# A change to a kernel

A Trainium2 kernel in raw Bass. Each change is traced through the code before it is run; then its result is given, and at the end why.

## The inputs

From the reference program:

~~~python
kernel_name = 'mk_seq_postln_d2_jaxref_r8_17c5dd'
~~~

The reference program's inputs, by name, type and shape:

~~~text
L0_attn_x: float32 [4, 512, 128]
L0_attn_Wq: float32 [128, 128]
L0_attn_bq: float32 [128]
L0_attn_Wk: float32 [128, 32]
L0_attn_bk: float32 [32]
L0_attn_Wv: float32 [128, 32]
L0_attn_bv: float32 [32]
L0_attn_ln_g: float32 [128]
L0_attn_ln_b: float32 [128]
L0_attn_Wo: float32 [128, 128]
L0_attn_bo: float32 [128]
L0_ffn_gate_w: float32 [8, 128]
L0_ffn_w1: float32 [8, 128, 704]
L0_ffn_w2: float32 [8, 704, 128]
L0_ffn_w3: float32 [8, 128, 704]
L1_attn_Wq: float32 [128, 64]
L1_attn_Wk: float32 [128, 64]
L1_attn_Wv: float32 [128, 128]
L1_ffn_W1: float32 [128, 512]
L1_ffn_b1: float32 [512]
L1_ffn_quantum_phases: float32 [512]
L1_ffn_quantum_weights_real: float32 [512]
L1_ffn_quantum_weights_imag: float32 [512]
L1_ffn_W2: float32 [512, 128]
L1_ffn_b2: float32 [128]
~~~

## The kernel

This version passes the check below. Parts that the changes do not touch are left out, as marked.

~~~python
from contextlib import ExitStack
import numpy as np
import concourse.bass as bass
from concourse import mybir
FP32 = mybir.dt.float32
FP32R = mybir.dt.float32r
BF16 = mybir.dt.bfloat16
I32 = mybir.dt.int32
ALU = mybir.AluOpType
ACT = mybir.ActivationFunctionType
AX = mybir.AxisListType
P = 128
B, S, D = 4, 512, 128
NT = S // P
H, G, HD = 4, 4, 8
NH = H * G
KV = H * HD
PARTS = 3
TERMS = PARTS * PARTS
ROWS = 96
E, FF0 = 4, 704
FULL = FF0 // P
TAIL = FF0 - FULL * P
NM = E * FF0 // P
DQ = 64
FF1 = 512
NF = FF1 // P
EPS = 1e-5
NEG = -1e30
SCALE0 = float(HD) ** -0.5
SCALE1 = float(DQ) ** -0.5
TWO_PI = 2.0 * np.pi
PI_C1 = 6.28125
PI_C2 = float(np.float32(TWO_PI - PI_C1))
TURN = float(np.nextafter(np.float32(TWO_PI), np.float32(0)))
ROUND = 1.5 * 2.0 ** 23
RSQRT_SEED = float(0x5F3759DF)
MAX_GROUPS = [(qt, h0, hn) for qt, hn in ((0, 4), (1, 2), (2, 1), (3, 1)) for h0 in range(0, NH, 2 * hn)]
UNITS = [[(0, h, 0, 0), (3, h, 512, 384), (1, h, 640, 128)] for h in range(H)]
UNITS.append([(2, h, 256 * h, 256) for h in range(H)])
NU = len(UNITS)
PLACE = {(kb, h): (u, col, q0) for u, unit in enumerate(UNITS) for kb, h, col, q0 in unit}
DOWN_BANKS = (5, 6, 7, 4)
W1_BANKS = [(0, 2, 7, 4)[m % 4] for m in range(NM)]
W3_BANKS = [(1, 3)[m % 2] if m < 4 else (3, 6, 1)[m % 3] for m in range(NM)]
W1_BEFORE = [max([k for k in range(m) if W1_BANKS[k] == W1_BANKS[m]], default=None) for m in range(NM)]
W3_BEFORE = [max([k for k in range(m) if W3_BANKS[k] == W3_BANKS[m]], default=None) for m in range(NM)]
GROUPS1 = [(0, 2), (2, 1), (3, 1)]
NB1 = len(GROUPS1)
EXPERT_TILES = [[FULL * e + j for j in range(FULL)] + [E * FULL + e // 2] for e in range(E)]
W_TURNS = 10
N_FRONT = 35
N_BACK = 51
X1, S1, T1, V1, A1 = (6, 8, 10), (11, 12, 17), (14, 15, 19), (15, 16), (12, 13, 18)
FILL = (8, 3, 4, 6)
DOWN_PIECES = NT * E * 2
DOWN_EARLY = 21
LN_STAGES = 12
X3_EARLY = 3
OUT_AT = 14
N_VEC = 4 * NF + E + 4
def tiles_of(dst, src):
    pairs = [(dst[:, 0:E * FULL, :].rearrange("p (e n) c -> p e (n c)", e=E), src[:, :, 0:FULL * P])]
    for m in range(E // 2):
        pairs.append((dst[:, E * FULL + m, :].rearrange("p (e c) -> p e c", e=2),
                      src[:, 2 * m:2 * m + 2, FULL * P:FF0]))
    return pairs
class Chain:
    def __init__(self, eng, sem, per):
        self.eng, self.sem, self.per = eng, sem, per
    def begin(self, b):
        self.base, self.n = b * self.per, 0
    def mark(self, ins):
        self.n += 1
        ins.then_inc(self.sem, 1)
    def wait(self):
        self.eng.wait_ge(self.sem, self.base + self.n)
    def link(self, ins):
        self.mark(ins)
        self.wait()
    def end(self):
        assert self.n == self.per, (self.n, self.per)
def build(nc, x, Wq0, bq0, Wk0, bk0, Wv0, bv0, ln_g, ln_b, Wo0, bo0, gate_w, w1, w2, w3,
          Wq1, Wk1, Wv1, fW1, fb1, theta, w_real, w_imag, fW2, fb2, out):
    ctx = ExitStack()
    with ctx:
        def sb(name, shape, dt=FP32):
            return ctx.enter_context(nc.sbuf_tensor(name, shape, dt))
        def sem(name):
            return ctx.enter_context(nc.semaphore(name))
        ident = sb("ident", [P, P])
        ident_h = sb("ident_h", [P, P], BF16)
        future_h = sb("future_h", [P, 4, P], BF16)
        before = sb("before", [P, E, E])
# ... lines 95 to 150 left out
        res = sb("res", [P, NT, D])
# ... lines 152 to 154 left out
        v1 = four[:, 1, :].rearrange("p (t d) -> p t d", t=NT)
        ang = four
        ang_n = sb("ang_n", [P, S])
        prob1 = (four[:, 2, :], ang_n[:], four[:, 2, :])
        probT1 = (four[:, 3, :], four[:, 0, :], four[:, 3, :])
# ... lines 160 to 163 left out
        nmax1 = sb("nmax1", [P, 2, NT])
# ... lines 165 to 173 left out
        ps = ctx.enter_context(nc.psum_tensor("ps", [P, 8, 512], FP32))
        q_scr = nc.dram_tensor("q_scr", (PARTS, HD, NH, S), BF16, kind="Internal").ap()
        k_scr = nc.dram_tensor("k_scr", (PARTS, HD, H, S), BF16, kind="Internal").ap()
# ... lines 177 to 223 left out
        pe_down = sem("pe_down")
# ... lines 225 to 241 left out
        dve_v1 = sem("dve_v1")
        dve_q1 = sem("dve_q1")
        dve_k1 = sem("dve_k1")
        dve_m1 = sem("dve_m1")
        dve_pT = sem("dve_pT")
        dve_r3 = sem("dve_r3")
        dve_x3 = sem("dve_x3")
        dve_x3lo = sem("dve_x3lo")
        dve_ang = sem("dve_ang")
        dve_act = sem("dve_act")
        dve_y = sem("dve_y")
        ch1 = sem("ch1")
        NG = len(MAX_GROUPS)
        NQ = G * NU
        block = ctx.enter_context(nc.Block())
        x_v = x.rearrange("b (t p) d -> b p t d", p=P)
        out_v = out.rearrange("b (t p) d -> b p t d", p=P)
        def row(ap, n):
            return ap.rearrange("(a n) -> a n", a=1).to_broadcast([P, n])
        N_FIRST, N_SMALL = 13, 10
        Z_DOWN, Z_CONST = 2, 8
        def first(b):
            return isinstance(b, int) and b == 0
        @block.sync
        def _(sp):
            def load(dst, src, done=w_in):
                sp.dma_start(dst, src).then_inc(done, 16)
            def load_x(b):
                if not first(b):
                    sp.wait_ge(x_res, 1 * b)
                sp.dma_start(xin[:], x_v[bass.ds(b, 1)].rearrange("a p t d -> p (a t) d")).then_inc(x_in, 16)
            def restack(b):
                for n, (scr, parts) in enumerate(((q_scr, qparts), (k_scr, kparts))):
                    sp.wait_ge(dve_qk, 2 * b + 1 + n)
                    for a in range(PARTS):
                        sp.dma_start(scr[a].rearrange("d h n -> h d n"), parts[:, a, :]).then_inc(qk_out, 16)
                sp.wait_ge(qk_out, 16 * 2 * PARTS * (b + 1))
                for a in range(PARTS):
                    rows = slice(PARTS * HD * a, PARTS * HD * (a + 1))
                    sp.dma_start(qstack[rows], q_scr[a].rearrange("d h n -> d (h n)").unsqueeze(0)
                                 .to_broadcast([PARTS, HD, NH * S])).then_inc(qk_in, 16)
                sp.dma_start(kstack[0:TERMS * HD], k_scr.rearrange("c d h n -> (c d) (h n)").unsqueeze(0)
                             .to_broadcast([PARTS, PARTS * HD, H * S])).then_inc(qk_in, 16)
            def restack_max(b):
                sp.wait_ge(dve_mrow, 2 * b + 2)
                for a in range(PARTS):
                    sp.dma_start(qstack[ROWS + a:ROWS + a + 1], mparts[:, a, :]).then_inc(m_in, 16)
            def store(b):
                sp.wait_ge(dve_y, 1 * b + 1)
                sp.dma_start(out_v[bass.ds(b, 1)].rearrange("a p t d -> p (a t) d"), y[:]).then_inc(y_out, 16)
            load_x(0)
            sp.wait_ge(w_pool, 1)
            for n, v in enumerate((theta, w_real, w_imag, fb1)):
                load(vec_rows[NF * n:NF * (n + 1), :], v.rearrange("(f p) -> f p", p=P), w_first)
            load(vec_rows[4 * NF:4 * NF + E, :], gate_w[0:E, :], w_first)
            for n, v in enumerate((bq0, ln_g, ln_b, bk0)):
                k = 4 * NF + E + n
                load(vec_rows[k:k + 1, 0:v.shape[0]], v.rearrange("(a n) -> a n", a=1), w_first)
# ... lines 300 to 302 left out
            load(bv_r[:], row(bv0, KV), w_first)
            for w, src in enumerate((w1, w3)):
                sp.dma_start(stage[:, w], src[0:E].rearrange("e d n -> d e n")).then_inc(w_up_in, 16)
            load(bo_r[:], row(bo0, D))
# ... lines 307 to 323 left out
            def element(b, more):
                if more:
                    load_x(b + 1)
                restack_max(b)
                if more:
                    restack(b + 1)
# ... lines 330 to 338 left out
        def _(pool):
# ... lines 340 to 356 left out
            pool.wait_ge(w_pool, 4)
            gp.tensor_copy(ident_h[:], ident[:]).then_inc(w_pool, 1)
            gp.memset(warm[:, 2:3], 0.0).then_inc(y_out, 1)
            def residual_x(b):
                if first(b):
                    pool.wait_ge(pe_proj, 1)
                else:
                    pool.wait_ge(dve_wo, 1 * b)
                gp.tensor_tensor(xres[:], xin[:], bo_r[:].unsqueeze(1).to_broadcast([P, NT, D]),
                                 ALU.add).then_inc(x_res, 1)
# ... lines 367 to 382 left out
            def residual_x3(b):
                pool.wait_ge(pe_x3, 1 * b + 1)
                gp.tensor_tensor(x3[:], x3[:], b2_r[:].unsqueeze(1).to_broadcast([P, NT, D]),
                                 ALU.add).then_inc(pool_x3, 1)
# ... lines 387 to 405 left out
        def _(act):
            sc = nc.scalar
            def xT_out(b):
                act.wait_ge(pe_proj, 4 * b + 1)
                if not (isinstance(b, int) and b < 3):
                    act.wait_ge(y_out, 16 * (b - 2) + 1)
                sc.activation(xT, ps[:, 0, :], ACT.Copy).then_inc(act_xT, 1)
            def load_table(func, n):
                sc.activation(warm[:, n:n + 1], ident[:, 0:1], func)
            def part(b, which, a):
                dst, src, bias = ((qparts, ps[:, 1, :], bq_c), (kparts, ps[0:KV, 2, :], bk_c[0:KV]))[which]
                if a == 0:
                    act.wait_ge(pe_proj, 4 * b + 2 + which)
                    if which == 0 and not first(b):
                        act.wait_ge(qk_out, 16 * 2 * PARTS * b)
                    sc.activation(dst[:, a, :], src, ACT.Identity, bias=bias).then_inc(act_part, 1)
                else:
                    act.wait_ge(dve_part, 3 * b + 1 + which)
                    sc.activation(dst[:, a, :], rest[which], ACT.Copy).then_inc(act_part, 1)
            def exps(b, n):
                g, u = n // NU, n % NU
                act.wait_ge(pe_unit, NQ * b + n + 1)
                if n == 0 and first(b):
                    act.wait_ge(w_lo, 7)
                if g < 2:
                    if u == 0 and not first(b):
                        act.wait_ge(pe_down, NT * b)
                else:
                    act.wait_ge(pe_av, G * b + g - 1)
                pair = 2 * (n % 2)
                sc.activation(probs[:, g % 2, u, :].rearrange("p (a n) -> p a n", a=2),
                              ps[:, pair:pair + 2, :], ACT.Exp, scale=SCALE0).then_inc(act_exp, 1)
            def zT_out(b):
                act.wait_ge(pe_tail, 4 * b + 1)
                sc.activation(zT[:], ps[:, 7, :], ACT.Identity, bias=lnb_c,
                              scale=lng_c).then_inc(act_zT, 1)
            def x1_hi_out(b):
                act.wait_ge(pe_tail, 4 * b + 3)
                if not first(b):
                    act.wait_ge(pe_up, 2 * NM * b)
                sc.activation(x1_hi[:], ps[:, 7, :], ACT.Copy).then_inc(act_x1T, 1)
            def x1T_out(b):
                act.wait_ge(dve_x1lo, 1 * b + 1)
                sc.activation(x1T[:], ps[:, 7, :], ACT.Copy).then_inc(act_x1T, 1)
            def gate_tanh(b):
                act.wait_ge(dve_lg, 2 * b + 2)
                sc.activation(lgx[:, 3], lgx[:, 2], ACT.Tanh).then_inc(act_gate, 1)
            def silus(b, m):
                act.wait_ge(pe_up, 2 * NM * b + 2 * m + 1)
                if not (first(b) and m < 3):
                    act.wait_ge(dve_hid, NM * b + m - 2)
                sc.activation(silu[:, m % 3, :], ps[:, W1_BANKS[m], :], ACT.Silu).then_inc(act_silu, 1)
            def qk1_out(b):
                act.wait_ge(pe_x2, 4 * b + 2)
                sc.activation(q1[:], ps[:, 6, :], ACT.Copy).then_inc(act_qk1, 1)
                act.wait_ge(pe_x2, 4 * b + 3)
                sc.activation(k1a[:], ps[:, 5, :], ACT.Copy).then_inc(act_qk1, 1)
            def exp1(b, n):
                t0, nt = GROUPS1[n]
                act.wait_ge(dve_m1, NB1 * b + n + 1)
                if n == 2:
                    act.wait_ge(pe_pT, NB1 * b + 1)
                col = 0
                for t in range(t0, t0 + nt):
                    w = (t + 1) * P
                    last = sc.activation(prob1[n][:, col:col + w], ps[:, 5 + n % 2, col:col + w], ACT.Exp,
                                         bias=nmax1[:, 1, t:t + 1], scale=SCALE1,
                                         accum_out=den1[:, 0, t:t + 1])
                    col += w
                last.then_inc(act_p1, 1)
            def x3_out(b):
                act.wait_ge(pe_x3, 1 * b + 1)
                sc.activation(x3_hi[:], ps[:, 6, :], ACT.Copy).then_inc(act_x3, 1)
            def hidden1_out(b, f):
                act.wait_ge(pe_h1, NF * b + f + 1)
                sc.activation(actT[:, f, :], ps[:, 5 + f % 2, :], ACT.Identity, bias=fb1_c[:, f:f + 1])
                sc.activation(ang[:, f, :], ps[:, 5 + f % 2, :], ACT.Identity, bias=th[:, 0, f:f + 1],
                              scale=0.1 / TWO_PI).then_inc(act_h1, 1)
            def sines(b, f):
                act.wait_ge(dve_ang, NF * b + f + 1)
                sc.activation(ang[:, f, :], ang[:, f, :], ACT.Sin, scale=TURN).then_inc(act_sin, 1)
            def rectify(b, f):
                act.wait_ge(dve_act, NF * b + f + 1)
                sc.activation(actT[:, f, :], actT[:, f, :], ACT.Relu).then_inc(act_relu, 1)
            xT_out(0)
            act.wait_ge(w_dve, 1)
            for a in range(2):
                for which in range(2):
                    part(0, which, a)
            act.wait_ge(w_dve, W_TURNS)
            sc.activation(th[:, 4:6, :], th[:, 2:4, :], ACT.Sin, scale=TURN).then_inc(w_act, 1)
            act.wait_ge(w_up_in, 32)
            for n, hi in enumerate(up_hi):
                for dst, src in tiles_of(hi, stage[:, n]):
                    sc.activation(dst, src, ACT.Copy).then_inc(w_hi, 1)
            act.wait_ge(w_in, 16 * N_SMALL)
            sc.activation(f1_hi[:], f1[:], ACT.Copy).then_inc(w_hi, 1)
            load_table(ACT.Exp, 1)
            def element(b, more, back):
                prev = b - 1
                for n in range(NQ):
                    exps(b, n)
                    if back and n == X1[1]:
                        qk1_out(prev)
                    for k in range(NB1):
                        if back and A1[k] == n:
                            exp1(prev, k)
                if more:
                    xT_out(b + 1)
                    part(b + 1, 0, 0)
                    part(b + 1, 1, 0)
                zT_out(b)
                load_table(ACT.Silu, 0)
                if back:
                    x3_out(prev)
                if back:
                    hidden1_out(prev, 0)
                if more:
                    part(b + 1, 0, 1)
                x1_hi_out(b)
                if more:
                    part(b + 1, 1, 1)
                x1T_out(b)
                if back:
                    hidden1_out(prev, 1)
                for m in range(NM):
                    if more and m in (1, 2):
                        act.wait_ge(dve_qk, 2 * b + 2 + m)
                    silus(b, m)
                    if back and m in (0, 1):
                        hidden1_out(prev, m + 2)
                    if back and m == 3:
                        for f in range(NF):
                            sines(prev, f)
                    if back and 6 <= m < 10:
                        rectify(prev, m - 6)
                    if m == 6:
                        gate_tanh(b)
                load_table(ACT.Exp, 1)
# ... lines 545 to 564 left out
        def _(pe):
            mm, tr = nc.tensor.matmul, nc.tensor.transpose
            def split3(dst, hi, lo, vhi, vlo):
                mm(dst, hi, vhi, start=True, stop=False)
                mm(dst, hi, vlo, start=False, stop=False)
                return mm(dst, lo, vhi, start=False, stop=True)
            def cols(t):
                return slice(t * P, (t + 1) * P)
            def project(b):
                pe.wait_ge(x_in, 16 * b + 16)
                for t in range(NT):
                    last = tr(ps[:, 0, cols(t)], xin[:, t, :], ident[:])
                last.then_inc(pe_proj, 1)
            def project_qk(b):
                pe.wait_ge(act_xT, 1 * b + 1)
                mm(ps[:, 1, :], wq0[:], xT, start=True, stop=True).then_inc(pe_proj, 1)
                mm(ps[0:KV, 2, :], wk0[:], xT, start=True, stop=True).then_inc(pe_proj, 1)
            def project_v(b):
                for t in range(NT):
                    last = mm(ps[:, 3, KV * t:KV * (t + 1)], xT[:, cols(t)], wv0[:], start=True, stop=True)
                last.then_inc(pe_proj, 1)
            def keep_clock(n, bank):
                for _ in range(n):
                    mm(ps[:, bank, 0:P], ident[:], ident[:], start=True, stop=True)
# ... lines 589 to 603 left out
            def transpose_max(b):
                pe.wait_ge(dve_max, NG * (b + 1))
                for t in range(NT):
                    last = tr(ps[0:NH, 0, cols(t)], negmax[:, t, :], ident[:])
                last.then_inc(pe_mrow, 1)
            def exact_unit(b, n):
                g, u = n // NU, n % NU
                pair = 2 * (n % 2)
                if n == 0:
                    pe.wait_ge(m_in, 16 * PARTS * (b + 1))
                if n >= 2:
                    pe.wait_ge(act_exp, NQ * b + n - 1)
                for kb, h, col, q0 in UNITS[u]:
                    n_q = S - q0
                    last = mm(ps[:, pair + col // 512, col % 512:col % 512 + n_q], kstack[:, h, cols(kb)],
                              qstack[:, H * g + h, q0:S], start=True, stop=True)
                last.then_inc(pe_unit, 1)
# ... lines 621 to 637 left out
            def transpose_o(b, t):
                if t == 0:
                    pe.wait_ge(dve_uT, G * (b + 1))
                if t >= 2:
                    pe.wait_ge(dve_o, NT * b + t - 1)
                for g in range(G):
                    last = tr(ps[:, (7, 4)[t % 2], cols(g)], uT[:, g, cols(t)], ident[:])
                last.then_inc(pe_o, 1)
            def transpose_z(b):
                pe.wait_ge(dve_z, 1 * b + 1)
                for t in range(NT):
                    last = tr(ps[:, 7, cols(t)], attn[:, t, :], ident[:])
                last.then_inc(pe_tail, 1)
            def project_out(b):
                pe.wait_ge(act_zT, 1 * b + 1)
                for t in range(NT):
                    last = mm(ps[:, 4, cols(t)], zT[:, cols(t)], wo0[:], start=True, stop=True)
                last.then_inc(pe_tail, 1)
            def transpose_x1(b):
                pe.wait_ge(dve_x1, 1 * b + 1)
                for t in range(NT):
                    last = tr(ps[:, 7, cols(t)], x1[:, t, :], ident[:])
                last.then_inc(pe_tail, 1)
            def gate(b):
                pe.wait_ge(act_x1T, 2 * b + 2)
                for t in range(NT):
                    last = mm(ps[:, 4, E * t:E * (t + 1)], x1T[:, cols(t)], gateT, start=True, stop=True)
                last.then_inc(pe_tail, 1)
            def experts_up(b, m, more, back):
                if m == 0:
                    pe.wait_ge(dve_x1lo, 1 * b + 1)
                if W1_BEFORE[m] is not None:
                    pe.wait_ge(act_silu, NM * b + W1_BEFORE[m] + 1)
                elif m == 1 and more:
                    pe.wait_ge(dve_part, 3 * b + 5)
                elif m == 3:
                    pe.wait_ge(dve_lg, 2 * b + 1)
                split3(ps[:, W1_BANKS[m], :], up_hi[0][:, m, :], up_lo[0][:, m, :],
                       x1_hi[:], x1_lo[:]).then_inc(pe_up, 1)
                if W3_BEFORE[m] is not None:
                    pe.wait_ge(dve_hid, NM * b + W3_BEFORE[m] + 1)
                elif m < 2 and more:
                    pe.wait_ge(dve_part, 3 * b + (4, 6)[m])
                elif m >= 2 and back:
                    pe.wait_ge(act_h1, NF * b)
                split3(ps[:, W3_BANKS[m], :], up_hi[1][:, m, :], up_lo[1][:, m, :],
                       x1_hi[:], x1_lo[:]).then_inc(pe_up, 1)
            def experts_down(b, n):
                t, e, half = n // (2 * E), n // 2 % E, n % 2
                if n == 0:
                    pe.wait_ge(dve_hid, NM * (b + 1))
                for j in ((0, 1, 2), (3, 4, 5))[half]:
                    last = mm(ps[:, DOWN_BANKS[t], cols(e)], hidT[:, EXPERT_TILES[e][j], cols(t)],
                              down[:, e * (FULL + 1) + j, :], start=(e == 0 and j == 0),
                              stop=(j == FULL), skip_group_check=True)
                if e == E - 1 and half:
                    last.then_inc(pe_down, 1)
            def project1(b, k):
                if k == 0:
                    pe.wait_ge(dve_x2, 1 * b + 1)
                    for t in range(NT):
                        last = tr(ps[:, 5, cols(t)], x2[:, t, :], ident[:])
                    last.then_inc(pe_x2, 1)
                elif k == 1:
                    pe.wait_ge(dve_x2T, 1 * b + 1)
                    mm(ps[:, 6, :], wq1[:].rearrange("p a d -> p (a d)"), x2T[:], start=True, stop=True).then_inc(pe_x2, 1)
                    mm(ps[:, 5, :], wk1[:].rearrange("p a d -> p (a d)"), x2T[:], start=True, stop=True).then_inc(pe_x2, 1)
                else:
                    pe.wait_ge(dve_q1, 1 * b + 1)
                    for t in range(NT):
                        last = mm(ps[:, 6, cols(t)], x2T[:, cols(t)], wv1[:], start=True, stop=True)
                    last.then_inc(pe_x2, 1)
            def scores1(b, n):
                t0, nt = GROUPS1[n]
                if n == 0:
                    pe.wait_ge(dve_k1, 1 * b + 1)
                elif n == 1:
                    pe.wait_ge(dve_v1, 1 * b + 1)
                else:
                    pe.wait_ge(dve_r3, NB1 * b + 1)
                col = 0
                for t in range(t0, t0 + nt):
                    w = (t + 1) * P
                    dst = ps[:, 5 + n % 2, col:col + w]
                    mm(dst, q1[:, cols(t)], k1a[:, 0:w], start=True, stop=False)
                    mm(dst, q1[:, cols(t)], k1b[:, 0:w], start=False, stop=False)
                    last = mm(dst[:, t * P:w], ident_h[:], future_h[:, 0, :], start=False, stop=True)
                    col += w
                last.then_inc(pe_s1, 1)
            def transpose_p1(b, n):
                t0, nt = GROUPS1[n]
                pe.wait_ge(act_p1, NB1 * b + n + 1)
                for k in range(sum(t + 1 for t in range(t0, t0 + nt))):
                    last = tr(ps[:, 5 + n % 2, cols(k)], prob1[n][:, cols(k)], ident[:])
                last.then_inc(pe_pT, 1)
            def values1(b, n):
                t0, nt = GROUPS1[n]
                pe.wait_ge(dve_pT, NB1 * b + n + 1)
                k = 0
                for t in range(t0, t0 + nt):
                    for kb in range(t + 1):
                        last = mm(ps[:, 5 + n % 2, cols(t - t0)], probT1[n][:, cols(k)], v1[:, kb, :],
                                  start=(kb == 0), stop=(kb == t))
                        k += 1
                last.then_inc(pe_av1, 1)
            def transpose_x3(b):
                pe.wait_ge(dve_x3, 1 * b + 1)
                for t in range(NT):
                    last = tr(ps[:, 6, cols(t)], x3[:, t, :], ident[:])
                last.then_inc(pe_x3, 1)
            def hidden1(b, f):
                if f == 0:
                    pe.wait_ge(dve_x3lo, 1 * b + 1)
                if f >= 2:
                    pe.wait_ge(act_h1, NF * b + f - 1)
                split3(ps[:, 5 + f % 2, :], f1_hi[:, cols(f)], f1_lo[:, cols(f)],
                       x3_hi[:], x3_lo[:]).then_inc(pe_h1, 1)
            def output1(b, f):
                if f == 0:
                    pe.wait_ge(act_h1, NF * b + 3)
                pe.wait_ge(act_relu, NF * b + f + 1)
                for t in range(NT):
                    last = mm(ps[:, 5, cols(t)], actT[:, f, cols(t)], f2[:, f, :], start=(f == 0 and t == 0),
                              stop=(f == NF - 1), skip_group_check=True)
                if f == NF - 1:
                    last.then_inc(pe_y, 1)
            pe.wait_ge(w_pool, Z_CONST)
            pe.wait_ge(w_first, 16 * N_FIRST)
            tr(ps[:, 5, 0:N_VEC], vec_rows[:], ident[0:N_VEC, 0:N_VEC]).then_inc(w_pe, 1)
            project(0)
            project_qk(0)
            project_v(0)
            pe.wait_ge(w_in, 16 * N_SMALL)
            def element(b, more, back):
                prev = b - 1
                for j in range(NG):
                    scores_for_max(b, j)
                    if back and j < DOWN_EARLY:
                        experts_down(prev, j)
                    elif not back:
                        keep_clock(2, 7)
                transpose_max(b)
                if back:
                    for n in range(DOWN_EARLY, DOWN_PIECES):
                        experts_down(prev, n)
                for n in range(NQ):
                    exact_unit(b, n)
                    for step, at in ((project1, X1), (scores1, S1), (transpose_p1, T1), (values1, V1)):
                        for k in range(len(at)):
                            if back and at[k] == n:
                                step(prev, k)
                    if n > NU and 1 <= n % NU <= 3:
                        values(b, n // NU - 1, n % NU - 1)
                values(b, G - 1, 0)
                if back:
                    values1(prev, NB1 - 1)
                values(b, G - 1, 1)
                values(b, G - 1, 2)
                for t in range(NT):
                    transpose_o(b, t)
                if more:
                    project(b + 1)
                    project_qk(b + 1)
                keep_clock(FILL[0], 0)
                transpose_z(b)
                keep_clock(FILL[1], 0)
                project_out(b)
                if back:
                    transpose_x3(prev)
                if more:
                    project_v(b + 1)
                if back:
                    hidden1(prev, 0)
                    hidden1(prev, 1)
                keep_clock(FILL[2], 0)
                transpose_x1(b)
                keep_clock(FILL[3], 0)
                if first(b):
                    pe.wait_ge(w_lo, 7)
                for m in range(NM):
                    experts_up(b, m, more, back)
                    if m == 1:
                        gate(b)
                        if back:
                            hidden1(prev, 2)
                            hidden1(prev, 3)
                    if back and 9 <= m < 13:
                        output1(prev, m - 9)
                if first(b):
                    pe.wait_ge(w_down_in, 16 * 2 * E)
            element(0, True, False)
            with pe.Fori(1, B - 1) as b:
                element(b, True, True)
            element(B - 1, False, True)
            for n in range(DOWN_PIECES):
                experts_down(B - 1, n)
            for k in range(3):
                project1(B - 1, k)
            for k in (0, 2):
                for step in (scores1, transpose_p1, values1):
                    for n in range(k, min(k + 2, NB1)):
                        step(B - 1, n)
            transpose_x3(B - 1)
            for f in range(NF):
                hidden1(B - 1, f)
            for f in range(NF):
                output1(B - 1, f)
        @block.vector
        def _(dve):
            ve = nc.vector
            front = Chain(dve, ch0, N_FRONT)
            back = Chain(dve, ch1, N_BACK)
            def per_tile(ap):
                return ap.unsqueeze(2).to_broadcast([P, NT, D])
            def layer_norm(chain, n, src, dst, done, stages=range(LN_STAGES), tiles=range(NT)):
                var, root, r, g = (ln_s[n][:, i, :] for i in range(4))
                for k in stages:
                    if k > 0:
                        chain.wait()
                    if k == 0:
                        for t in tiles:
                            last = ve.bn_stats(stats[n][:, t, :], src[:, t, :])
                        chain.mark(last)
                    elif k == 1:
                        ve.memset(r[:, 0:1], 0.0)
                        for t in range(NT):
                            last = ve.bn_aggr(mv[n][:, t, :], stats[n][:, t, :])
                        chain.mark(last)
                    elif k == 2:
                        chain.mark(ve.tensor_scalar(var, mv[n][:, :, 1], EPS, None, ALU.add))
                    elif k == 3:
                        chain.mark(ve.tensor_scalar(root.bitcast(I32), var.bitcast(I32), -0.5, RSQRT_SEED,
                                                    ALU.mult, ALU.add))
                    elif k == 4:
                        chain.mark(ve.scalar_tensor_tensor(g, root, -0.5, var, ALU.mult, ALU.mult))
                    elif k < LN_STAGES - 1:
                        if k % 2:
                            ins = ve.tensor_tensor(r, g, root, ALU.mult)
                        else:
                            if k < LN_STAGES - 2:
                                ve.scalar_tensor_tensor(g, r, 1.5, g, ALU.add, ALU.mult)
                            ins = ve.scalar_tensor_tensor(root, r, 1.5, root, ALU.add, ALU.mult)
                        chain.mark(ins)
                    else:
                        for t in range(NT):
                            last = ve.tensor_scalar(dst[:, t, :], src[:, t, :], mv[n][:, t, 0:1],
                                                    root[:, t:t + 1], ALU.subtract, ALU.mult)
                        last.then_inc(done, 1)
            def part_rest(b, which, a):
                dst, src, bias = ((qparts, ps[:, 1, :], bq_c), (kparts, ps[0:KV, 2, :], bk_c[0:KV]))[which]
                work = rest[which]
                dve.wait_ge(act_part, 4 * b + 2 * a - 1 + which)
                if a == 1:
                    ve.scalar_tensor_tensor(work, src, bias, dst[:, 0, :], ALU.add,
                                            ALU.subtract).then_inc(dve_part, 1)
                else:
                    ve.tensor_tensor(dst[:, 2, :], work, dst[:, 1, :], ALU.subtract).then_inc(dve_qk, 1)
            def values_in(b):
                dve.wait_ge(pe_proj, 4 * b + 4)
                if not first(b):
                    dve.wait_ge(pe_av, G * b)
                ve.tensor_tensor(vext[:, :, :, 0:HD],
                                 ps[:, 3, 0:NT * KV].rearrange("p (t h d) -> p t h d", t=NT, h=H),
                                 bv_r[:].rearrange("p (a h d) -> p a h d", a=1, h=H).to_broadcast([P, NT, H, HD]),
                                 ALU.add).then_inc(dve_part, 1)
            def maxima(b, j):
                qt, h0, hn = MAX_GROUPS[j]
                n = (qt + 1) * P
                dve.wait_ge(pe_max, NG * b + j + 1)
                if j == 0 and not first(b):
                    dve.wait_ge(pe_mrow, 1 * b)
                pair = 2 * (j % 2)
                ve.tensor_reduce(negmax[:, qt, h0:h0 + 2 * hn].rearrange("p (a h) -> p a h", a=2),
                                 ps[:, pair:pair + 2, 0:hn * n].rearrange("p a (h n) -> p a h n", h=hn),
                                 axis=AX.X, op=ALU.max, negate=True).then_inc(dve_max, 1)
            def max_parts(b):
                dve.wait_ge(pe_mrow, 1 * b + 1)
                if not first(b):
                    dve.wait_ge(m_in, 16 * PARTS * b)
                front.link(ve.tensor_copy(mparts[:, 0, :], ps[0:NH, 0, :]))
                ve.tensor_tensor(mrow[:], ps[0:NH, 0, :], mparts[:, 0, :], ALU.subtract).then_inc(dve_mrow, 1)
                dve.wait_ge(dve_mrow, 2 * b + 1)
                front.link(ve.tensor_copy(mparts[:, 1, :], mrow[:]))
                ve.tensor_tensor(mparts[:, 2, :], mrow[:], mparts[:, 1, :], ALU.subtract).then_inc(dve_mrow, 1)
            def uT_out(b, g):
                dve.wait_ge(pe_av, G * b + g + 1)
                ve.tensor_copy(uT[:, g, :], ps[:, (7, 4)[g % 2], :]).then_inc(dve_uT, 1)
# ... lines 925 to 937 left out
            def norm_z(b, k):
                if k == 0:
                    dve.wait_ge(dve_o, NT * (b + 1))
                    if not first(b):
                        dve.wait_ge(pe_tail, 4 * b)
                layer_norm(front, 0, att, attn, dve_z, (k,), (NT - 1,))
            def norm_x1(b, k):
                if k == 0:
                    dve.wait_ge(pe_tail, 4 * b + 2)
                    dve.wait_ge(x_res, 1 * b + 1)
                    ve.tensor_tensor(res1[:].rearrange("p t d -> p (t d)"), ps[:, 4, :],
                                     xres[:].rearrange("p t d -> p (t d)"), ALU.add).then_inc(dve_wo, 1)
                    dve.wait_ge(dve_wo, 1 * b + 1)
                    if not first(b):
                        dve.wait_ge(dve_y2, 2 * b)
                layer_norm(front, 0, res1, x1, dve_x1, (k,))
            def x1_lower(b):
                dve.wait_ge(act_x1T, 2 * b + 1)
                ve.tensor_tensor(x1_lo[:], ps[:, 7, :], x1_hi[:].bitcast(FP32), ALU.subtract).then_inc(dve_x1lo, 1)
# ... lines 957 to 986 left out
            def gate_weights(b):
                dve.wait_ge(act_gate, 1 * b + 1)
                ve.scalar_tensor_tensor(cw[:], lgx[:, 3], 1.0, lgx[:, 0], ALU.add, ALU.mult).then_inc(dve_cw, 1)
            def expert_hidden(b, m):
                dve.wait_ge(act_silu, NM * b + m + 1)
                dve.wait_ge(pe_up, 2 * NM * b + 2 * m + 2)
                if m == 0:
                    dve.wait_ge(pe_av, G * (b + 1))
                ve.tensor_tensor(hidT[:, m, :], silu[:, m % 3, :], ps[:, W3_BANKS[m], :],
                                 ALU.mult).then_inc(dve_hid, 1)
            def mix(b, tiles):
# ... lines 998 to 1000 left out
                for e in range(E):
                    for t in tiles:
                        if e == 0:
                            dve.wait_ge(pe_down, NT * b + t + 1)
                        src = x1 if e == 0 else res
                        ins = ve.scalar_tensor_tensor(res[:, t, :], ps[:, DOWN_BANKS[t], e * D:(e + 1) * D],
                                                      cw[:, t, e:e + 1], src[:, t, :], ALU.mult, ALU.add)
                    if e < E - 1:
                        back.link(ins)
                ins.then_inc(dve_y2, 1)
            def norm_x2(b):
                mix(b, range(NT - 1))
                dve.wait_ge(dve_y2, 2 * b + 1)
                for t in range(NT - 1):
                    ve.bn_stats(stats[1][:, t, :], res[:, t, :])
                mix(b, (NT - 1,))
                dve.wait_ge(dve_y2, 2 * (b + 1))
                layer_norm(back, 1, res, x2, dve_x2, tiles=(NT - 1,))
            def x2T_out(b):
                dve.wait_ge(pe_x2, 4 * b + 1)
                ve.tensor_copy(x2T[:], ps[:, 5, :]).then_inc(dve_x2T, 1)
            def v1_out(b):
                dve.wait_ge(pe_x2, 4 * b + 4)
                ve.tensor_copy(four[:, 1, :], ps[:, 6, :]).then_inc(dve_v1, 1)
            def qk_halves1(b):
                dve.wait_ge(act_qk1, 2 * b + 1)
                ve.tensor_tensor(q1[64:P, :], ps[64:P, 6, :], q1[64:P, :].bitcast(FP32),
                                 ALU.subtract).then_inc(dve_q1, 1)
                dve.wait_ge(act_qk1, 2 * b + 2)
                ve.tensor_copy(k1b[64:P, :], ps[64:P, 5, :])
                back.link(ve.tensor_tensor(k1b[0:64, :], ps[0:64, 5, :], k1a[0:64, :].bitcast(FP32),
                                           ALU.subtract))
                ve.tensor_tensor(k1a[64:P, :], ps[64:P, 5, :], k1a[64:P, :].bitcast(FP32),
                                 ALU.subtract).then_inc(dve_k1, 1)
            def maximum1(b, n):
                t0, nt = GROUPS1[n]
                dve.wait_ge(pe_s1, NB1 * b + n + 1)
                col = 0
                for t in range(t0, t0 + nt):
                    w = (t + 1) * P
                    last = ve.tensor_reduce(nmax1[:, 0, t:t + 1], ps[:, 5 + n % 2, col:col + w], axis=AX.X,
                                            op=ALU.max, negate=True)
                    col += w
                back.link(last)
                ve.tensor_scalar(nmax1[:, 1, t0:t0 + nt], nmax1[:, 0, t0:t0 + nt], SCALE1, None,
                                 ALU.mult).then_inc(dve_m1, 1)
            def probs_out1(b, n):
                t0, nt = GROUPS1[n]
                dve.wait_ge(pe_pT, NB1 * b + n + 1)
                if n == 2:
                    dve.wait_ge(pe_av1, NB1 * b + 1)
                w = P * sum(t + 1 for t in range(t0, t0 + nt))
                ve.tensor_copy(probT1[n][:, 0:w], ps[:, 5 + n % 2, 0:w]).then_inc(dve_pT, 1)
            def attend1(b, n):
                t0, nt = GROUPS1[n]
                dve.wait_ge(act_p1, NB1 * b + n + 1)
                back.link(ve.reciprocal(den1[:, 1, t0:t0 + nt], den1[:, 0, t0:t0 + nt]))
                dve.wait_ge(pe_av1, NB1 * b + n + 1)
                for t in range(t0, t0 + nt):
                    last = ve.scalar_tensor_tensor(res[:, t, :], ps[:, 5 + n % 2, (t - t0) * D:(t - t0 + 1) * D],
                                                   den1[:, 1, t:t + 1], x2[:, t, :], ALU.mult, ALU.add)
                last.then_inc(dve_r3, 1)
            def norm_x3(b, k):
                if k == 0:
                    dve.wait_ge(dve_r3, NB1 * (b + 1))
                layer_norm(back, 1, res, x3, dve_x3, (k,))
            def x3_lower(b):
                dve.wait_ge(act_x3, 1 * b + 1)
                ve.tensor_tensor(x3_lo[:], ps[:, 6, :], x3_hi[:].bitcast(FP32), ALU.subtract).then_inc(dve_x3lo, 1)
            def angle(b, f, k):
                a = ang[:, f, :]
                if k == 0:
                    dve.wait_ge(act_h1, NF * b + f + 1)
                    if f:
                        dve.wait_ge(dve_ang, NF * b + f)
                    back.mark(ve.tensor_scalar(ang_n[:], a, ROUND, ROUND, ALU.add, ALU.subtract))
                else:
                    back.wait()
                    ve.tensor_tensor(a, a, ang_n[:], ALU.subtract).then_inc(dve_ang, 1)
            def activate(b, f):
                dve.wait_ge(act_sin, NF * b + f + 1)
                ve.scalar_tensor_tensor(actT[:, f, :], ang[:, f, :], th[:, 1, f:f + 1],
                                        actT[:, f, :], ALU.mult, ALU.add).then_inc(dve_act, 1)
            def norm_out(b, k):
                if k == 0:
                    dve.wait_ge(pe_y, 1 * b + 1)
                    dve.wait_ge(pool_x3, 1 * b + 1)
                    back.link(ve.tensor_tensor(res[:].rearrange("p t d -> p (t d)"), ps[:, 5, :],
                                               x3[:].rearrange("p t d -> p (t d)"), ALU.add))
                    dve.wait_ge(y_out, 16 * b + 1)
                layer_norm(back, 1, res, y, dve_y, (k,))
                if k == LN_STAGES - 1:
                    back.end()
            def prepare():
                k = [1]
                def step(ins):
                    k[0] += 1
                    ins.then_inc(w_dve, 1)
                    dve.wait_ge(w_dve, k[0])
                step(ve.tensor_scalar(th[:, 6, :], theta_c, 1.0 / TWO_PI, None, ALU.mult))
                step(ve.tensor_scalar(th[:, 6, :], th[:, 6, :], ROUND, ROUND, ALU.add, ALU.subtract))
                step(ve.scalar_tensor_tensor(th[:, 7, :], th[:, 6, :], -PI_C1, theta_c, ALU.mult, ALU.add))
                step(ve.scalar_tensor_tensor(th[:, 7, :], th[:, 6, :], -PI_C2, th[:, 7, :], ALU.mult, ALU.add))
                step(ve.tensor_scalar(th[:, 7, :], th[:, 7, :], 1.0 / TWO_PI, 0.5, ALU.mult, ALU.min))
                step(ve.tensor_scalar(th[:, 2, :], th[:, 7, :], -0.5, None, ALU.max))
                step(ve.tensor_scalar(th[:, 7, :], th[:, 2, :], 0.25, None, ALU.add))
                step(ve.tensor_scalar(th[:, 6, :], th[:, 7, :], ROUND, ROUND, ALU.add, ALU.subtract))
                step(ve.tensor_tensor(th[:, 3, :], th[:, 7, :], th[:, 6, :], ALU.subtract))
                assert k[0] == W_TURNS
                dve.wait_ge(w_act, 1)
                step(ve.tensor_tensor(th[:, 6, :], th[:, 5, :], w_real_c, ALU.mult))
                step(ve.tensor_tensor(th[:, 7, :], th[:, 4, :], w_imag_c, ALU.mult))
                step(ve.tensor_tensor(th[:, 6, :], th[:, 6, :], th[:, 7, :], ALU.add))
                step(ve.scalar_tensor_tensor(th[:, 0, :], fb1_c, 0.1 / TWO_PI, th[:, 2, :], ALU.mult, ALU.add))
                step(ve.scalar_tensor_tensor(th[:, 1, :], th[:, 6, :], 0.1, w_imag_c, ALU.mult, ALU.mult))
            ve.memset(qstack[64:P].rearrange("p h n -> p (h n)").bitcast(FP32), 0.0)
            ve.memset(kstack[64:P].rearrange("p h n -> p (h n)").bitcast(FP32), 0.0).then_inc(w_zero, 1)
# ... lines 1118 to 1129 left out
            def element(b, more, has_back):
# ... lines 1131 to 1167 left out
                for k in range(LN_STAGES):
                    norm_x1(b, k)
                    if has_back and k == 0:
                        x3_lower(prev)
                if more:
# ... lines 1173 to 1183 left out
                for m in range(NM):
                    expert_hidden(b, m)
                    if m == 0:
                        gate_choice(b, 0)
                    if has_back and m in (1, 2):
                        angle(prev, m + 1, 0)
                        angle(prev, m + 1, 1)
                    if has_back and 3 <= m < 7:
                        activate(prev, m - 3)
                    if 2 <= m < 6:
                        for k in (2 * m - 3, 2 * m - 2):
                            gate_choice(b, k)
                    if m == 7:
                        gate_weights(b)
                        front.end()
                    if has_back and OUT_AT <= m < OUT_AT + LN_STAGES // 2:
                        norm_out(prev, 2 * (m - OUT_AT))
                        norm_out(prev, 2 * (m - OUT_AT) + 1)
            element(0, True, False)
            with dve.Fori(1, B - 1) as b:
                element(b, True, True)
            element(B - 1, False, True)
            last_b = B - 1
            norm_x2(last_b)
            x2T_out(last_b)
            qk_halves1(last_b)
            v1_out(last_b)
            for k in (0, 2):
                for step in (maximum1, probs_out1, attend1):
                    for n in range(k, min(k + 2, NB1)):
                        step(last_b, n)
            for k in range(LN_STAGES):
                norm_x3(last_b, k)
            x3_lower(last_b)
            for f in range(NF):
                for k in range(2):
                    angle(last_b, f, k)
                if f >= 2:
                    activate(last_b, f - 2)
            activate(last_b, 2)
            activate(last_b, 3)
            for k in range(LN_STAGES):
                norm_out(last_b, k)
_INS = ['L0_attn_x', 'L0_attn_Wq', 'L0_attn_bq', 'L0_attn_Wk', 'L0_attn_bk', 'L0_attn_Wv', 'L0_attn_bv',
        'L0_attn_ln_g', 'L0_attn_ln_b', 'L0_attn_Wo', 'L0_attn_bo', 'L0_ffn_gate_w', 'L0_ffn_w1', 'L0_ffn_w2',
        'L0_ffn_w3', 'L1_attn_Wq', 'L1_attn_Wk', 'L1_attn_Wv', 'L1_ffn_W1', 'L1_ffn_b1',
        'L1_ffn_quantum_phases', 'L1_ffn_quantum_weights_real', 'L1_ffn_quantum_weights_imag', 'L1_ffn_W2',
        'L1_ffn_b2']
def kernel(**inputs):
    import concourse.bacc as _bacc
    from concourse.bass_utils import run_bass_kernel_spmd as _run
    nc = _bacc.Bacc("TRN2", target_bir_lowering=False, num_devices=1)
    arrays, args = {}, []
    for name in _INS:
        a = np.ascontiguousarray(inputs[name])
        arrays[f"in_{name}"] = a
        args.append(nc.dram_tensor(f"in_{name}", a.shape, mybir.dt.from_np(a.dtype), kind="ExternalInput").ap())
    args.append(nc.dram_tensor("out_0", (B, S, D), FP32, kind="ExternalOutput").ap())
    build(nc, *args)
    r = _run(nc, [arrays], core_ids=[0])
    return r.results[0]["out_0"]
~~~

## The check

Each version is built for the chip and then run in the instruction-level simulator with its race detector on. The run must end, and the outputs must be finite and agree with the reference within bounds. A version can fail by a data race, a semaphore race, a deadlock, NaN or inf, wrong values, a read of memory that it has not written, or a refusal by the build. The simulator fills memory that was never written with NaN and refuses most reads of bytes that still belong to an earlier tile.

## Change 1, to the kernel above

~~~diff
--- before.py
+++ after.py
@@ -52,7 +52,8 @@
 N_FRONT = 35
 N_BACK = 51
 X1, S1, T1, V1, A1 = (6, 8, 10), (11, 12, 17), (14, 15, 19), (15, 16), (12, 13, 18)
-FILL = (8, 3, 4, 6)
+FILL = (8, 3, 8, 6)
+TAIL_FILL = (22, 3, 3, 6, 8, 4, 18, 6, 14)
 DOWN_PIECES = NT * E * 2
 DOWN_EARLY = 21
 LN_STAGES = 12
@@ -260,6 +261,10 @@
             return ap.rearrange("(a n) -> a n", a=1).to_broadcast([P, n])
         N_FIRST, N_SMALL = 13, 10
         Z_DOWN, Z_CONST = 2, 8
+        def final(b):
+            return isinstance(b, int) and b == B - 1
+        def bank1(b, n):
+            return (5, 6, 0 if final(b) else 5)[n]
         def first(b):
             return isinstance(b, int) and b == 0
         @block.sync
@@ -468,7 +473,7 @@
                 col = 0
                 for t in range(t0, t0 + nt):
                     w = (t + 1) * P
-                    last = sc.activation(prob1[n][:, col:col + w], ps[:, 5 + n % 2, col:col + w], ACT.Exp,
+                    last = sc.activation(prob1[n][:, col:col + w], ps[:, bank1(b, n), col:col + w], ACT.Exp,
                                          bias=nmax1[:, 1, t:t + 1], scale=SCALE1,
                                          accum_out=den1[:, 0, t:t + 1])
                     col += w
@@ -713,12 +718,12 @@
                     pe.wait_ge(dve_k1, 1 * b + 1)
                 elif n == 1:
                     pe.wait_ge(dve_v1, 1 * b + 1)
-                else:
+                elif not final(b):
                     pe.wait_ge(dve_r3, NB1 * b + 1)
                 col = 0
                 for t in range(t0, t0 + nt):
                     w = (t + 1) * P
-                    dst = ps[:, 5 + n % 2, col:col + w]
+                    dst = ps[:, bank1(b, n), col:col + w]
                     mm(dst, q1[:, cols(t)], k1a[:, 0:w], start=True, stop=False)
                     mm(dst, q1[:, cols(t)], k1b[:, 0:w], start=False, stop=False)
                     last = mm(dst[:, t * P:w], ident_h[:], future_h[:, 0, :], start=False, stop=True)
@@ -728,7 +733,7 @@
                 t0, nt = GROUPS1[n]
                 pe.wait_ge(act_p1, NB1 * b + n + 1)
                 for k in range(sum(t + 1 for t in range(t0, t0 + nt))):
-                    last = tr(ps[:, 5 + n % 2, cols(k)], prob1[n][:, cols(k)], ident[:])
+                    last = tr(ps[:, bank1(b, n), cols(k)], prob1[n][:, cols(k)], ident[:])
                 last.then_inc(pe_pT, 1)
             def values1(b, n):
                 t0, nt = GROUPS1[n]
@@ -736,7 +741,7 @@
                 k = 0
                 for t in range(t0, t0 + nt):
                     for kb in range(t + 1):
-                        last = mm(ps[:, 5 + n % 2, cols(t - t0)], probT1[n][:, cols(k)], v1[:, kb, :],
+                        last = mm(ps[:, bank1(b, n), cols(t - t0)], probT1[n][:, cols(k)], v1[:, kb, :],
                                   start=(kb == 0), stop=(kb == t))
                         k += 1
                 last.then_inc(pe_av1, 1)
@@ -831,15 +836,19 @@
             element(B - 1, False, True)
             for n in range(DOWN_PIECES):
                 experts_down(B - 1, n)
+            keep_clock(TAIL_FILL[0], 4)
             for k in range(3):
                 project1(B - 1, k)
-            for k in (0, 2):
-                for step in (scores1, transpose_p1, values1):
-                    for n in range(k, min(k + 2, NB1)):
-                        step(B - 1, n)
+                keep_clock(TAIL_FILL[1 + k], 4)
+            for n, step in enumerate((scores1, transpose_p1, values1)):
+                for k in range(NB1):
+                    step(B - 1, k)
+                keep_clock(TAIL_FILL[4 + n], 4)
             transpose_x3(B - 1)
+            keep_clock(TAIL_FILL[7], 4)
             for f in range(NF):
                 hidden1(B - 1, f)
+            keep_clock(TAIL_FILL[8], 4)
             for f in range(NF):
                 output1(B - 1, f)
         @block.vector
@@ -1038,7 +1047,7 @@
                 col = 0
                 for t in range(t0, t0 + nt):
                     w = (t + 1) * P
-                    last = ve.tensor_reduce(nmax1[:, 0, t:t + 1], ps[:, 5 + n % 2, col:col + w], axis=AX.X,
+                    last = ve.tensor_reduce(nmax1[:, 0, t:t + 1], ps[:, bank1(b, n), col:col + w], axis=AX.X,
                                             op=ALU.max, negate=True)
                     col += w
                 back.link(last)
@@ -1050,14 +1059,14 @@
                 if n == 2:
                     dve.wait_ge(pe_av1, NB1 * b + 1)
                 w = P * sum(t + 1 for t in range(t0, t0 + nt))
-                ve.tensor_copy(probT1[n][:, 0:w], ps[:, 5 + n % 2, 0:w]).then_inc(dve_pT, 1)
+                ve.tensor_copy(probT1[n][:, 0:w], ps[:, bank1(b, n), 0:w]).then_inc(dve_pT, 1)
             def attend1(b, n):
                 t0, nt = GROUPS1[n]
                 dve.wait_ge(act_p1, NB1 * b + n + 1)
                 back.link(ve.reciprocal(den1[:, 1, t0:t0 + nt], den1[:, 0, t0:t0 + nt]))
                 dve.wait_ge(pe_av1, NB1 * b + n + 1)
                 for t in range(t0, t0 + nt):
-                    last = ve.scalar_tensor_tensor(res[:, t, :], ps[:, 5 + n % 2, (t - t0) * D:(t - t0 + 1) * D],
+                    last = ve.scalar_tensor_tensor(res[:, t, :], ps[:, bank1(b, n), (t - t0) * D:(t - t0 + 1) * D],
                                                    den1[:, 1, t:t + 1], x2[:, t, :], ALU.mult, ALU.add)
                 last.then_inc(dve_r3, 1)
             def norm_x3(b, k):
@@ -1208,10 +1217,9 @@
             x2T_out(last_b)
             qk_halves1(last_b)
             v1_out(last_b)
-            for k in (0, 2):
-                for step in (maximum1, probs_out1, attend1):
-                    for n in range(k, min(k + 2, NB1)):
-                        step(last_b, n)
+            for step in (maximum1, probs_out1, attend1):
+                for n in range(NB1):
+                    step(last_b, n)
             for k in range(LN_STAGES):
                 norm_x3(last_b, k)
             x3_lower(last_b)
~~~

### Trace

1. Hunks in order.
   - `FILL[2]` goes from 4 to 8, and `TAIL_FILL` appears with nine counts.
   - `final(b)` and `bank1(b, n)` are new: banks (5, 6, 5), or (5, 6, 0) when b is the integer 3.
   - `exp1` reads PSUM bank `bank1`.
   - `scores1` writes `bank1`, and for the final element n = 2 drops its wait on `dve_r3`.
   - `transpose_p1` and `values1` write `bank1`.
   - PE tail: `keep_clock(..., 4)` is added after `experts_down`, after each `project1`, after each attention phase, after `transpose_x3` and after `hidden1`. The three attention phases now run over all three groups.
   - `maximum1`, `probs_out1` and `attend1` read `bank1`.
   - DVE tail: the three phases run over all groups.

2. Bank selection. Inside `Fori`, b is not an int, so `final` is false and the banks are 5, 6, 5, equal to the old 5 + n % 2. In `element(B - 1, ...)` the back steps take `prev = b - 1` = 2, which is not final. Only the tail calls with b = 3 take bank 0. The DVE passes `last_b = B - 1`, also an int. The ACT tail call lies in lines 545 to 564, left out. The printed `exp1` uses the same function of b, and nothing rests on those lines here.

3. Does `FILL[2]` = 8 disturb bank 0? The fill runs before `transpose_x1`, at the place of the old four matmuls. With `more`, `project(b + 1)` wrote bank 0, and `project_qk` then waited `act_xT >= b + 2`, so ACT had finished reading bank 0. The next real write there is `experts_up` m = 0 with start=True. Four more copies add no new reader, so this closes.

4. Is bank 0 free for `scores1(3, 2)`? The last users are `W1_BANKS[m]` = 0 for m = 0, 4, ..., 20, read by `silus`. NM = 22. `experts_down(3, 0)` waits `dve_hid >= NM * 4` = 88. Each `expert_hidden` waits `act_silu` for its m, so the silu of m = 20 is complete. The line `pe.wait_ge(dve_hid, NM * (b + 1))` closes it.

5. Does the removed `dve_r3` wait leave another buffer open? It protected bank 5 between `attend1(0)` and the scores of group 2, and that group now uses bank 0. Its SBUF operands `q1`, `k1a` and `k1b` are only read, after `dve_k1`, for which `scores1(3, 0)` waited. The shared `prob1[2]` = `four[:, 2, :]` is still guarded in `exp1` by `pe_pT >= 3 * b + 1` = 10. The shared `probT1[2]` = `four[:, 3, :]` is guarded by `pe_av1 >= 10`. Both close.

6. Can the reordered phases deadlock? PE issues scores 0, 1, 2 against `dve_k1` and `dve_v1`, both signalled before `maximum1`. DVE does maxima 0, 1, 2 after `pe_s1` 10, 11, 12 and gives `dve_m1` 10, 11, 12.
   - `exp1(0)` gives `act_p1` 10, then transpose 0 gives `pe_pT` 10, which `exp1(2)` needs.
   - `probs_out1(0)` gives `dve_pT` 10. PE goes through transposes 1 and 2 first, which need only `act_p1` 11 and 12, then `values1(0)` gives `pe_av1` 10. That meets the wait in `probs_out1(2)`, which gives `dve_pT` 12 for `values1(2)`.
   - `attend1` 0 to 2 wait `pe_av1` 10 to 12 and raise `dve_r3` to 12, as `norm_x3` needs.

   No cycle shows in the printed lines.

7. Do the attention banks hold under the new order? `values1(3, 0)` writes bank 5 after `dve_pT` 10, so the copy of the transposes is done. `attend1(0)` reads bank 5 later, and the next bank 5 writer is `hidden1(3, 0)`. That follows `dve_x3lo`, which follows `norm_x3` and so all the attends. Bank 6 is next overwritten by `transpose_x3`, after `dve_x3`. Group 2 stays within 4 * 128 = 512 columns of bank 0. The back chain gets the same number of links in a new order, each wait being base + n, so `back.end()` still finds 51.

8. What does `keep_clock(n, 4)` touch? The body is `mm(ps[:, bank, 0:P], ident[:], ident[:], start=True, stop=True)`, repeated n times with no wait. So it writes bank 4, columns 0 to 127, on all 128 partitions. The operand forms are legal: SBUF inputs, PSUM output.

9. Who owns bank 4 at the first call, `keep_clock(TAIL_FILL[0], 4)`? `DOWN_BANKS = (5, 6, 7, 4)`, so t = 3 accumulates in bank 4. For n = 24 to 31, `experts_down` writes `ps[:, 4, cols(e)]`. With e = 0 that is columns 0 to 127, the very columns of the fill. The last piece, n = 31, raises `pe_down` to 16, and the 22 fill matmuls follow at once on PE.

10. Who reads bank 4? DVE in `norm_x2(3)` runs `mix(b, range(NT - 1))`, waits on `dve_y2`, runs three `bn_stats`, then `mix(b, (NT - 1,))`. That last call waits `pe_down >= 4 * 3 + 3 + 1` = 16 and reads `ps[:, DOWN_BANKS[3], 0:128]` for e = 0. Its enabling value is reached just before the fill starts.

11. Is there a wait on PE between them? The loop `for n in range(DOWN_PIECES)` waits only at n = 0, for `dve_hid`. `keep_clock` has none. The first wait tied to the mix is `pe.wait_ge(dve_x2, 1 * b + 1)` in `project1(3, 0)`, which comes after the 22 matmuls. Lines 998 to 1000 inside `mix` run on DVE and cannot hold PE back. So write and read of bank 4 are unordered.

12. The effect is more than a shared bank. The fill replaces expert 0's product for tile 3 with the identity if it lands first. If it overlaps the read, it is TensorE writing and VectorE reading one bank × quadrant, which the Trainium skill's PSUM page calls a `PSUM_COLLISION` that the hardware does not arbitrate. The unordered pair exists on every schedule.

13. The later fills in bank 4 come after `project1(3, 0)` waited for `dve_x2` = 4, which follows the mix. No printed tail reader uses bank 4 afterwards, so those fills close.

14. Weighing: phase order, bank 0 and the dropped wait hold. The first tail fill overwrites a live accumulator in bank 4 with no ordering against the DVE read. The race detector should meet this before any output comparison; wrong values would be the later symptom. The forecast is a data race on PSUM bank 4, columns 0 to 127.

Verdict before the run: it fails with a data race (chance of passing: 3 in 100).

### Result

The version failed with a data race.

~~~text
PsumBankConflict: PSUM bank conflict (core 0): DVE READ(ps) and the earlier PE WRITE(ps) both use PSUM bank 4, partitions 0-31, and nothing orders them: the earlier instruction is PE instruction #2497 and engine DVE is only synchronized with PE instructions through #2487.
Prior Instruction I-3652 :  PE Matmult out=[dt.float32@ps_set+2048:[[4096, 128], [1, 128]]] in=[dt.float32@ident_set:[[128, 128], [1, 128]], dt.float32@ident_set:[[128, 128], [1, 128]]] start_tensor_calc=True stop_tensor_calc=True tile_size=(128, 128) tile_position=(0, 0) 
Current Instruction I-5425 : DVE TensorScalarPtr wait:S[pe_down]>=16 out=[dt.float32@res_set+384:[[512, 128], [1, 128]]] in=[dt.float32@ps_set+2048:[[4096, 128], [1, 128]], dt.float32@cw_set+12:[[16, 128], [1, 1]], dt.float32@x1_set+384:[[512, 128], [1, 128]]] op0=AluOpType.mult reverse0=False op1=AluOpType.add reverse1=False apply_transpose=False is_tensor_scalar_addr=False is_scalar_tensor_tensor=True is_tensor_tensor_scan=False negate_second_output=False  update:S[ch1]++1
~~~

## Trying a fix

Steps 9 to 11 found it: I-3652, PE #2497, writes `ps_set+2048`, bank 4; I-5425 reads it on DVE after `pe_down>=16`, synchronized only through #2487. The first fill needs a bank without readers: bank 0 avoids delaying it behind `dve_x2`. Step 13 clears the later fills.

~~~diff
--- before.py
+++ after.py
@@ -837,5 +837,5 @@
             for n in range(DOWN_PIECES):
                 experts_down(B - 1, n)
-            keep_clock(TAIL_FILL[0], 4)
+            keep_clock(TAIL_FILL[0], 0)
             for k in range(3):
                 project1(B - 1, k)
~~~

The last `silus` reads of bank 0 precede `dve_hid` 88, which PE awaits in `experts_down(3, 0)`. The fill and `scores1(3, 2)` then write bank 0 in PE order, and the latter starts afresh. No count or allocation changes. The remaining risk is a second fault in the reordered attention phases, especially against the left-out ACT tail; the printed waits of `exp1` make that unlikely. Chance of passing: 93 in 100.

The patched version passed the check.

The run confirms that bank 0 is free for the first fill and that the eight later fills may stay in bank 4, as step 13 argued; the patched version was not run on a chip. The patch cures the fault: the fill no longer touches the live sums, and no wait is added. It gives up neither a fill nor any part of the change. The forecast weighed a left-out ACT tail, and its "unlikely" leaned partly on a guess; the run found no fault there.

## Why change 1 failed

The deciding rule is in the code: an increment by the last PE producer of a bank releases its reader but does not hold back the next PE write. Before the change no printed tail step wrote bank 4 after `experts_down`. `project1(3, 0)` waits for `dve_x2` before it writes bank 5.

A chip could be harmed too, depending on timing: a fill landing first would replace expert 0's sum for tile 3 (not run).

The trace in hindsight. The forecast was right, and by the real cause. Steps 9 to 11 decided it: they placed tile 3's sums in bank 4, matched the DVE read to its semaphore value, and found no PE wait before the 22 fills.

The patched version keeps `bank1`, the dropped `dve_r3` wait, the three-group phase order and `FILL[2]` = 8. That settles for the simulator the doubts of steps 3 to 7. Step 6 rested partly on the left-out ACT tail order.

To carry over. When dummy matmuls are added to keep the PE busy, list the last reader of the bank they write and find, ahead of them on PE, a wait that can pass only after that read; the semaphore raised by the bank's last producer on PE does not protect the reader.
